# A change to a kernel

A Trainium2 kernel in raw Bass. Each change is traced through the code before it is run; then its result is given, and at the end why.

## The inputs

From the reference program:

~~~python
kernel_name = 'mk_vit_tower_cls_d2_tok_img1024_r4_d69e80'
~~~

The reference program's inputs, by name, type and shape:

~~~text
x: float32 [8, 512, 256, 4]
cls_tok: float32 [1, 1, 256]
L0_tok_weight: float32 [256, 4]
L0_tok_weighted_sum: float32 [256, 256]
L0_attn_sf_w: float32 [256, 256]
L0_attn_sf_b: float32 [256]
L0_attn_mask: float32 [256, 256]
L0_attn_wq: float32 [256, 256]
L0_attn_bq: float32 [256]
L0_attn_wk: float32 [256, 256]
L0_attn_bk: float32 [256]
L0_attn_wv: float32 [256, 256]
L0_attn_bv: float32 [256]
L0_attn_wo: float32 [256, 256]
L0_attn_bo: float32 [256]
L0_attn_ff1_w: float32 [1024, 256]
L0_attn_ff1_b: float32 [1024]
L0_attn_ff2_w: float32 [256, 1024]
L0_attn_ff2_b: float32 [256]
L0_attn_g1: float32 [256]
L0_attn_b1: float32 [256]
L0_attn_g2: float32 [256]
L0_attn_b2: float32 [256]
L0_attn_g3: float32 [256]
L0_attn_b3: float32 [256]
L0_ffn_w_gate: float32 [704, 256]
L0_ffn_w_up: float32 [704, 256]
L0_ffn_w_down: float32 [256, 704]
L1_attn_w_in: float32 [1024, 256]
L1_attn_b_in: float32 [1024]
L1_attn_w_conv: float32 [512, 1, 4]
L1_attn_b_conv: float32 [512]
L1_attn_w_xproj: float32 [32, 512]
L1_attn_w_dt: float32 [16, 512]
L1_attn_b_dt: float32 [16]
L1_attn_w_out: float32 [256, 512]
L1_ffn_W_qkv: float32 [256, 768]
L1_ffn_b_qkv: float32 [768]
L1_ffn_W_gate: float32 [256, 8]
L1_ffn_b_gate: float32 [8]
L1_ffn_W_experts: float32 [8, 256, 256]
L1_ffn_b_experts: float32 [8, 256]
~~~

## The kernel

This version passes the check below. Parts that the changes do not touch are left out, as marked.

~~~python
import concourse.bass as bass
from concourse import mybir
from contextlib import ExitStack
import numpy as np
FP32 = mybir.dt.float32
BF16 = mybir.dt.bfloat16
U32 = mybir.dt.uint32
ALU = mybir.AluOpType
ACT = mybir.ActivationFunctionType
AX = mybir.AxisListType.X
P = 128
B, S, D, DP1 = 8, 512, 256, 4
KD = D // P
NH, HD = 16, 16
# ... lines 15 to 19 left out
TB = S // P
# ... lines 21 to 39 left out
def past(eng, sem, value):
    if not isinstance(value, int) or value > 0:
        eng.wait_ge(sem, value)
class Chain:
    def __init__(self, eng, sem, base=0):
        self.eng, self.sem, self.base, self.n = eng, sem, base, 0
    def did(self, ins):
        ins.then_inc(self.sem, 1)
        self.n += 1
    def wait(self):
        self.eng.wait_ge(self.sem, self.base + self.n)
    def link(self, ins):
        self.did(ins)
        self.wait()
class Area:
# ... lines 55 to 57 left out
    def sb(self, name, shape, dt=FP32):
        return self.ctx.enter_context(self.nc.sbuf_tensor(f"{self.name}_{name}", shape, dt))
# ... lines 60 to 73 left out
class Ahead:
    def __init__(self, region, sem):
        self.region, self.sem, self.at, self.loads = region, sem, 0, []
    def take(self, *shape):
        n = int(np.prod(shape))
        view = self.region[:, self.at:self.at + n]
        self.at += n
        if len(shape) == 1:
            return view
        names = "abc"[:len(shape)]
        sizes = {m: shape[i] for i, m in enumerate(names)}
        return view.rearrange(f"p ({' '.join(names)}) -> p {' '.join(names)}", **sizes)
# ... lines 86 to 106 left out
def pass_constants(nc, env, io):
    a = Area(nc, "const")
    with a.ctx:
        s_in = a.sem("in")
        s_zero = a.sem("zero")
        block = a.block()
        @block.sync
        def _(sp):
            sp.dma_start(env.ident[:, :], io["ident"]).then_inc(s_in, 16)
            sp.dma_start(env.cols[:, :], io["cols"]).then_inc(s_in, 16)
            sp.wait_ge(s_zero, 1)
            sp.dma_start(env.h[0:B, 0, :], io["cls_tok"][0].to_broadcast([B, D])).then_inc(s_in, 16)
# ... lines 119 to 121 left out
        def _(dve):
            nc.vector.memset(env.h[:, 0, :], 0.0).then_inc(s_zero, 1)
# ... lines 124 to 126 left out
def pass_tokens(nc, env, io):
    a = Area(nc, "tok")
    KT = DP1 * KD
    ps = env.ps
    with a.ctx:
# ... lines 132 to 153 left out
        def _(sp):
            load_weight(sp, wsT[:, :, :], io["wsT"], s_w)
            sp.dma_start(wd[:, :, :], io["wdT"].rearrange("d o -> (d o)").rearrange("(a n) -> a n", a=1)
                         .to_broadcast([P, DP1 * D]).rearrange("p (d o) -> p d o", d=DP1)).then_inc(s_w, 16)
# ... lines 158 to 161 left out
            for s, u, n in tiles(sp):
                if known(s) == 0:
                    continue
                for half, used in enumerate((s_tok0, s_tok)):
                    if known(s) >= 3:
                        sp.wait_ge(used, s - 2)
                    ks = slice(half * KT // 2, (half + 1) * KT // 2)
                    sp.dma_start(xin[:, u, ks, :], io["xk"][s - 1, :, ks, :]).then_inc(s_xin[2 * half + u], 16)
# ... lines 170 to 228 left out
        def _(pool):
            pool.wait_ge(s_bc, 1)
            for s, u, n in tiles(pool):
# ... lines 232 to 240 left out
                ch.link(nc.gpsimd.tensor_tensor(t1[:, 3:4], t1[:, 2:3], env.eps[:, :], ALU.add))
# ... lines 242 to 245 left out
        def _(dve):
# ... lines 247 to 251 left out
            for k in range(KD):
                last = nc.vector.tensor_copy(b_rep[:, k, :], col(env, "b1", k).to_broadcast([P, P]))
# ... lines 254 to 261 left out
            for s, u, n in tiles(dve, 5):
                ch = Chain(dve, c_dve, s)
                if known(s) >= 1:
                    dve.wait_ge(s_h, s)
                ch.link(nc.vector.bn_stats(st[:, :], env.h[:, s, :]))
# ... lines 267 to 272 left out
                nc.vector.tensor_scalar(x0[:, u, :], env.h[:, s, :], mv[:, u, 0:1], rs[:, u, 0:1],
                                        ALU.subtract, ALU.mult).then_inc(s_x0, 1)
# ... lines 275 to 280 left out
class Norm:
# ... lines 282 to 304 left out
    def apply(self, dve, src, s, u, s_T):
# ... lines 306 to 308 left out
        self.nc.vector.tensor_scalar(self.z[:, u, :], src, self.mv[:, u, 0:1], self.rs[:, u:u + 1],
                                     ALU.subtract, ALU.mult).then_inc(self.s_z, 1)
QK_W = 4 * P
def pass_qkv(nc, env, io):
    a = Area(nc, "qkv")
    ps = env.ps
    with a.ctx:
# ... lines 316 to 322 left out
        rest = a.sb("rest", [P, 2, QK_W])
        parts = a.sb("parts", [P, 2, 3, QK_W], BF16)
        ln = Norm(nc, env, a)
        s_rep, s_pb, s_bias, s_fold, s_kbd = (a.sem(n) for n in ("rep", "pb", "bias", "fold", "kbd"))
        s_T, s_zT, s_qk, s_v, s_qkf, s_p0, s_rest, s_p1, s_p2, s_va, s_c, s_cls = (
            a.sem(n) for n in ("T", "zT", "qk", "v", "qkf", "p0", "rest", "p1", "p2", "va", "c", "cls"))
        s_out, s_vout, s_cout = a.sems("out", 2), a.sems("vout", 2), a.sems("cout", 2)
        s_took = a.sem("took")
# ... lines 331 to 334 left out
        def _(sp):
            def class_out(s, u):
                sp.wait_ge(s_cls, s)
                sp.sem_inc(s_took, 1)
                sp.dma_start(io["cls_w"][:, s - 1, :], cls_s[:, u, :]).then_inc(s_cout[u], 16)
            for s, u, n in tiles(sp, 5):
                sp.wait_ge(s_p2, s + 1)
                sp.dma_start(io["qk_parts"][:, :, :, s, :].rearrange("c m p t -> p (c m) t"),
                             parts[:, u, :, :].rearrange("p c (m t) -> p (c m) t", t=P)).then_inc(s_out[u], 16)
# ... lines 344 to 347 left out
            sp.wait_ge(s_out[0], 16 * ((NT + 1) // 2))
            sp.wait_ge(s_out[1], 16 * (NT // 2))
# ... lines 350 to 354 left out
        def _(pe):
# ... lines 356 to 389 left out
            def class_scores(s, u):
                pe.wait_ge(s_kbd, 1)
                pe.wait_ge(s_qkf, s + 1)
                if known(s) >= 3:
                    pe.wait_ge(s_cls, s - 2)
# ... lines 395 to 408 left out
        def _(act):
# ... lines 410 to 418 left out
            def take_qk(s, u, n):
# ... lines 420 to 431 left out
                if known(s) >= 2:
                    act.wait_ge(s_p2, s - 1)
                    act.wait_ge(s_out[u], 16 * n)
                nc.scalar.copy(parts[:, u, 0, :], qkf[:, u, :]).then_inc(s_p0, 1)
            def take_class(s, u, n):
# ... lines 437 to 439 left out
                nc.scalar.activation(cls_s[:, u, :], ps[0:NH, 6 + u, 0:P], ACT.Relu).then_inc(s_cls, 1)
# ... lines 441 to 450 left out
        def _(pool):
            def third(s, u):
                pool.wait_ge(s_p1, s + 1)
                nc.gpsimd.tensor_tensor(parts[:, u, 2, :], rest[:, u, :], parts[:, u, 1, :], ALU.subtract)\
# ... lines 455 to 462 left out
        def _(dve):
            for k in range(KD):
                last = nc.vector.tensor_copy(b_rep[:, k, :], col(env, "b2", k).to_broadcast([P, P]))
# ... lines 466 to 479 left out
            def split(s, u):
                dve.wait_ge(s_p0, s + 1)
                past(dve, s_p2, s - 1)
                nc.vector.tensor_tensor(rest[:, u, :], qkf[:, u, :], parts[:, u, 0, :], ALU.subtract).then_inc(s_rest, 1)
                dve.wait_ge(s_rest, s + 1)
                nc.vector.tensor_copy(parts[:, u, 1, :], rest[:, u, :]).then_inc(s_p1, 1)
# ... lines 486 to 510 left out
HG = 4
NG = NH // HG
HALF = NH // 2
PQ = (0, 0, 0, 1, 1, 2)
PK = (0, 1, 2, 0, 1, 0)
def load_half(sp, io, b, half, qs, ks, v, cls_w, sem):
    heads = slice(half * HALF, (half + 1) * HALF)
    for c in range(len(PQ)):
        for m, dst, part in ((half, qs, PQ[c]), (2 + half, ks, PK[c])):
# ... lines 520 to 525 left out
def pass_causal(nc, env, io):
    a = Area(nc, "causal")
    ps = env.ps
    R = HD * len(PQ)
    with a.ctx:
        qs = a.sb("qs", [R, 2, HALF, S], BF16)
        ks = a.sb("ks", [R, 2, HALF, S], BF16)
# ... lines 533 to 541 left out
        w = env.early[0][:, 0:HG * 2 * S].rearrange("p (j u t) -> p j u t", j=HG, u=2)
        ctx = a.sb("ctx", [P, 2, S])
        den = a.sb("den", [P, 2, TB, HG])
        s_w, s_z0, s_prod, s_c8, s_vps, s_vbd = (a.sem(n) for n in ("w", "z0", "prod", "c8", "vps", "vbd"))
        s_load = a.sems("load", 2)
        s_sc, s_relu, s_p = (a.sems(n, HG) for n in ("sc", "relu", "p"))
        s_pv, s_ctxs, s_t, s_o, c_dve = (a.sem(n) for n in ("pv", "ctxs", "t", "o", "c_dve"))
        block = a.block()
        STEPS = NG * TB
        @block.sync
        def _(sp):
# ... lines 553 to 556 left out
            for half in range(2):
                load_half(sp, io, 0, half, qs[:, half], ks[:, half], v[:, half], cls_w[:, half, :], s_load[half])
            env.ahead["mlp"].start(sp)
            with sp.Fori(1, B) as b:
                for half in range(2):
                    sp.wait_ge(s_pv, STEPS * (b - 1) + STEPS // 2 * (half + 1))
                    load_half(sp, io, b, half, qs[:, half], ks[:, half], v[:, half], cls_w[:, half, :], s_load[half])
        @block.tensor
        def _(pe):
# ... lines 566 to 573 left out
            def scores(b, g, kt):
                q = STEPS * b + TB * g + kt
                half, hh = g // 2, HG * (g % 2)
                if kt == 0 and g % 2 == 0:
                    pe.wait_ge(s_load[half], 16 * LOADS * (b + 1))
                for j in range(HG):
                    past(pe, s_p[j] if j % 2 else s_relu[j], q)
                    nc.tensor.matmul(ps[:, j, kt * P:S], ks[:, half, hh + j, kt * P:(kt + 1) * P],
                                     qs[:, half, hh + j, kt * P:S], start=True, stop=True).then_inc(s_sc[j], 1)
            def class_value(b, g):
                past(pe, s_ctxs, NG * b + g - 1)
                nc.tensor.matmul(ps[:, 4 + g % 2, :], vbd[:, HG * g:HG * (g + 1), :].rearrange("h a d -> h (a d)"),
                                 cls_w[:, g // 2, :], start=True, stop=False, skip_group_check=True)
            def values(b, g, kt):
                q = STEPS * b + TB * g + kt
                half, hh = g // 2, HG * (g % 2)
                bank = 4 + g % 2
                for j in range(HG):
                    pe.wait_ge(s_p[j], q + 1)
                    last = nc.tensor.matmul(ps[2 * HD * j:2 * HD * j + HD + 1, bank, kt * P:S],
                                            v[:, half, kt, (hh + j) * (HD + 1):(hh + j + 1) * (HD + 1)],
                                            w[:, j, kt % 2, 0:S - kt * P], start=False, stop=(kt == TB - 1),
                                            skip_group_check=True, tile_position=(0, 2 * HD * j))
                last.then_inc(s_pv, 1)
            def turn(b, g):
                n = NG * b + g
                pe.wait_ge(s_ctxs, n + 1)
                past(pe, s_o, n)
# ... lines 602 to 604 left out
                last.then_inc(s_t, 1)
            def batch(b, first=False):
                for g in range(NG):
                    for kt in range(TB):
# ... lines 609 to 614 left out
                        if g or kt:
                            values(b, g if kt else g - 1, kt - 1 if kt else TB - 1)
                        elif not first:
                            values(b - 1, NG - 1, TB - 1)
# ... lines 619 to 623 left out
            values(B - 1, NG - 1, TB - 1)
            turn(B - 1, NG - 1)
        @block.scalar
        def _(act):
            def weigh(b, g, kt):
                q = STEPS * b + TB * g + kt
                for j in (0, 2):
                    act.wait_ge(s_sc[j], q + 1)
                    past(act, s_pv, q - 1)
                    nc.scalar.activation(w[:, j, kt % 2, 0:S - kt * P], ps[:, j, kt * P:S], ACT.Relu).then_inc(s_relu[j], 1)
            def take(b, g):
                n = NG * b + g
                act.wait_ge(s_pv, TB * (n + 1))
                past(act, s_t, n - 1)
                nc.scalar.copy(ctx[:, g % 2, :], ps[:, 4 + g % 2, :]).then_inc(s_ctxs, 1)
            def batch(b, first=False):
                for g in range(NG):
                    for kt in range(TB):
                        weigh(b, g, kt)
                        if kt == 0:
                            if g:
                                take(b, g - 1)
                            elif not first:
                                take(b - 1, NG - 1)
# ... lines 648 to 650 left out
            take(B - 1, NG - 1)
        @block.gpsimd
        def _(pool):
            with pool.Fori(0, B) as b:
                for g in range(NG):
                    for kt in range(TB):
                        for j in (0, 2):
                            pool.wait_ge(s_relu[j], STEPS * b + TB * g + kt + 1)
                            nc.gpsimd.tensor_tensor(w[:, j, kt % 2, 0:P], w[:, j, kt % 2, 0:P], causal[:, 0:P],
                                                    ALU.mult).then_inc(s_p[j], 1)
        @block.vector
        def _(dve):
            ch = Chain(dve, c_dve)
            nc.vector.memset(vbd[:, :, :], 0.0)
            nc.vector.memset(env.o[:, 0, :], 0.0)
            ch.link(nc.vector.tensor_tensor(prod[:, :, :], env.qk0[:, 0:2, :], env.qk0[:, 2:4, :], ALU.mult))
            dve.sem_inc(s_prod, 1)
            dve.wait_ge(s_c8, 1)
            ch.link(nc.vector.tensor_scalar(c8[:, 0, :], ps[0:B, 6, 0:NH], 0.0, None, ALU.max))
            ch.link(nc.vector.tensor_scalar(c8[:, 1, :], c8[:, 0, :], 1e-9, None, ALU.add))
            ch.link(nc.vector.reciprocal(c8[:, 2, :], c8[:, 1, :]))
            ch.link(nc.vector.tensor_tensor(c8[:, 3, :], c8[:, 0, :], c8[:, 2, :], ALU.mult))
            dve.wait_ge(s_w, 64)
            nc.vector.tensor_tensor(env.o[0:B, 0, :].rearrange("p (h d) -> p h d", d=HD),
                                    v0[0:B, :].rearrange("p (h d) -> p h d", d=HD + 1)[:, :, 0:HD],
                                    c8[:, 3, :].rearrange("p (h a) -> p h a", a=1).to_broadcast([B, NH, HD]), ALU.mult)
# ... lines 677 to 680 left out
            def weigh(b, g, kt):
                q = STEPS * b + TB * g + kt
                for j in (1, 3):
                    dve.wait_ge(s_sc[j], q + 1)
                    past(dve, s_pv, q - 1)
                    nc.vector.scalar_tensor_tensor(w[:, j, kt % 2, 0:S - kt * P], ps[:, j, kt * P:S], 0.0,
                                                   causal[:, 0:S - kt * P], ALU.max, ALU.mult).then_inc(s_p[j], 1)
            def divide(b, g):
                n = NG * b + g
                dve.wait_ge(s_t, n + 1)
                sums = ps[:, 6, :].rearrange("p (t j d) -> p t j d", j=HG, d=2 * HD)
                ch = Chain(dve, c_dve, 5 + 2 * n)
                ch.link(nc.vector.tensor_scalar(den[:, 0, :, :], sums[:, :, :, HD:HD + 1].rearrange("p t j d -> p t (j d)"),
                                                1e-9, None, ALU.add))
                ch.link(nc.vector.reciprocal(den[:, 1, :, :], den[:, 0, :, :]))
                for t in range(TB):
                    o = env.o[:, 1 + TB * b + t, HG * HD * g:HG * HD * (g + 1)].rearrange("p (j d) -> p j d", d=HD)
                    last = nc.vector.tensor_tensor(o, sums[:, t, :, 0:HD],
                                                   den[:, 1, t, :].rearrange("p (j a) -> p j a", a=1)
                                                   .to_broadcast([P, HG, HD]), ALU.mult)
                last.then_inc(s_o, 1)
# ... lines 702 to 717 left out
class Quantizer:
    def __init__(self, ch, x, val, spacing, small):
# ... lines 720 to 722 left out
        self.ch, self.val, self.spacing = ch, val, spacing
        self.x_blocks, self.val_blocks = blocks(x), blocks(val)
        self.top, self.sc, self.ri, self.r1 = (small[:, i, 0:nb] for i in range(4))
        self.each = [v.rearrange("p (n a) -> p n a", a=1).to_broadcast([P, nb, BLK]) for v in (self.ri, self.sc)]
def round_blocks(nc, rows, done):
    for q in rows:
        q.ch.did(nc.vector.tensor_reduce(q.top, q.x_blocks, AX, ALU.max, apply_absolute_value=True))
# ... lines 730 to 750 left out
    for q, sem in zip(rows, done):
        q.ch.wait()
        nc.vector.tensor_tensor(q.val, q.val, q.spacing, ALU.subtract).then_inc(sem, 1)
RLINKS = 8
def pass_mlp(nc, env, io):
    a = Area(nc, "mlp")
    ps = env.ps
    KF = FF // P
    T_O, T_Z, X2, FA, FB, F2 = range(6)
    with a.ctx:
# ... lines 761 to 874 left out
        def _(dve):
# ... lines 876 to 893 left out
            def round_weights(n):
# ... lines 895 to 897 left out
                q = Quantizer(Chain(dve, c_w, RLINKS * n), piece, wv[:, :], wsp[:, :], w_small)
# ... lines 899 to 917 left out
def pass_fp4(nc, env, io):
    a = Area(nc, "fp4")
    ps = env.ps
    GW = I4 // 2
    T_Z, G0, U0, T_H, DN = 0, 1, 3, 5, 7
    with a.ctx:
# ... lines 924 to 1033 left out
        def _(pool):
# ... lines 1035 to 1040 left out
            def scale(s, u, rounded, val, small, free, out, done):
# ... lines 1042 to 1044 left out
                nc.gpsimd.tensor_tensor(blocks(out), blocks(val[:, u, :]),
                                        small[:, u, 1, :].rearrange("p (n a) -> p n a", a=1).to_broadcast([P, nb, BLK]),
# ... lines 1047 to 1065 left out
        def _(dve):
            nc.vector.memset(hq[:, I4:IP], 0.0)
            def row_z(s, u):
                dve.wait_ge(ln.s_z, s + 1)
                past(dve, s_zq, s - 1)
                return Quantizer(Chain(dve, c_z, RLINKS * s), ln.z[:, u, :], zv[:, u, :], zsp[:, u, :], z_small[:, u])
            def row_h(s, u):
                dve.wait_ge(s_hh, s + 1)
                past(dve, s_hq, s - 1)
                return Quantizer(Chain(dve, c_h, RLINKS * s), hh[:, u, :], hv[:, u, :], hsp[:, u, :], h_small[:, u])
# ... lines 1076 to 1096 left out
def pass_ssm_in(nc, env, io):
    a = Area(nc, "ssm")
    ps = env.ps
    X0, Z16, T0, PR = 0, 4, 5, 7
    H = DC - 1
    with a.ctx:
# ... lines 1103 to 1259 left out
        def _(dve):
# ... lines 1261 to 1271 left out
            def convolve(b):
                n = b + 1
                w = width(b)
                for m in range(MI):
                    ch = Chain(dve, c_dve, 4 + (DC - 1) * (MI * (n - 1) + m)) if w == S else None
# ... lines 1277 to 1282 left out
                    ch.link(nc.vector.tensor_scalar(cv[:, m, :], xb[:, m, 0:S], wc[0], None, ALU.mult))
                    for j in range(1, DC):
                        ins = nc.vector.scalar_tensor_tensor(cv[:, m, :], xb[:, m, j:j + S], wc[j], cv[:, m, :],
                                                             ALU.mult, ALU.add)
                        if j < DC - 1:
                            ch.link(ins)
# ... lines 1289 to 1293 left out
            ch = Chain(dve, c_dve)
# ... lines 1295 to 1297 left out
            dve.sem_inc(s_xb0, 1)
# ... lines 1299 to 1303 left out
def pass_scan(nc, env, io):
    a = Area(nc, "scan")
    ps = env.ps
    with a.ctx:
# ... lines 1308 to 1322 left out
        def _(act):
# ... lines 1324 to 1328 left out
            nc.scalar.activation(t[:, EX, :], t[:, ABS, :], ACT.Exp, scale=-1.0).then_inc(s_e, 1)
# ... lines 1330 to 1332 left out
            nc.scalar.activation(t[:, AA, :], t[:, M, :], ACT.Exp, scale=-1.0).then_inc(s_a, 1)
# ... lines 1334 to 1351 left out
        def _(dve):
            ch = Chain(dve, c_dve)
# ... lines 1354 to 1358 left out
            ch.link(nc.vector.tensor_scalar(t[:, U, :], x[:, DT_IN, :], b_dt[:, :], None, ALU.add))
            dve.wait_ge(s_l, 1)
            ch.link(nc.vector.scalar_tensor_tensor(t[:, DEL, :], t[:, U, :], 0.0, t[:, LN1, :], ALU.max, ALU.add))
            nc.vector.tensor_tensor(t[:, M, :], t[:, AABS, :], t[:, DEL, :], ALU.mult).then_inc(s_m, 1)
            ch.link(nc.vector.tensor_tensor(t[:, BX, :], x[:, B_IN, :], t[:, DEL, :], ALU.mult))
            ch.link(nc.vector.tensor_tensor(t[:, BX, :], t[:, BX, :], x[:, X_IN, :], ALU.mult))
            dve.wait_ge(s_a, 1)
            ch.link(nc.vector.tensor_tensor_scan(t[:, HS, :], t[:, AA, :], t[:, BX, :], 0.0, ALU.mult, ALU.add))
# ... lines 1367 to 1382 left out
def pass_moe(nc, env, io):
    a = Area(nc, "moe")
    ps = env.ps
    T_Z, QK, V, T_C, CS, E0, BE = 0, 1, 2, 3, 4, 5, 7
    with a.ctx:
# ... lines 1388 to 1394 left out
        rest = a.sb("rest", [P, 2, QK_W])
        parts = a.sb("parts", [P, 2, 3, QK_W], BF16)
# ... lines 1397 to 1404 left out
        s_T, s_zT, s_g, s_mx, s_ex, s_comb, s_qk, s_v, s_qkf, s_p0, s_rest, s_p1, s_p2, s_va, s_c, s_cs = (
            a.sem(n) for n in ("T", "zTs", "g", "mx", "ex", "comb", "qk", "vs", "qkfs", "p0", "rests", "p1", "p2", "va",
                               "c", "cs"))
        s_E, s_acc, s_TC, s_cT, s_be, s_beh, c_g = (a.sem(n) for n in ("E", "acc", "TC", "cTs", "be", "beh", "c_g"))
        s_out, s_vout = a.sems("out", 2), a.sems("vout", 2)
# ... lines 1410 to 1412 left out
        def _(sp):
            for s, u, n in tiles(sp, 5):
                sp.wait_ge(s_p2, s + 1)
                sp.dma_start(io["qk_parts"][:, :, :, s, :].rearrange("c m p t -> p (c m) t"),
                             parts[:, u, :, :].rearrange("p c (m t) -> p (c m) t", t=P)).then_inc(s_out[u], 16)
                sp.wait_ge(s_va, s + 1)
                sp.dma_start(io["v_all"][s], v[:, u, :, :].rearrange("p h d -> p (h d)")).then_inc(s_vout[u], 16)
            for u in range(2):
                sp.wait_ge(s_out[u], 16 * ((NT + 1 - u) // 2))
# ... lines 1422 to 1488 left out
        def _(act):
            act.wait_ge(s_fold, 1)
            def of(s, u, n):
                act.wait_ge(s_mx, s + 1)
                nc.scalar.activation(g[:, u, 1, :], g[:, u, 0, :], ACT.Exp, bias=g1[:, u, 0:1],
                                     accum_out=g1[:, u, 1:2]).then_inc(s_ex, 1)
                act.wait_ge(s_qk, s + 1)
                if known(s) >= 2:
                    act.wait_ge(s_p2, s - 1)
                    act.wait_ge(s_out[u], 16 * n)
# ... lines 1499 to 1508 left out
                nc.scalar.copy(parts[:, u, 0, :], qkf[:, u, :]).then_inc(s_p0, 1)
# ... lines 1510 to 1521 left out
        def _(pool):
            def third(s, u):
                pool.wait_ge(s_p1, s + 1)
                nc.gpsimd.tensor_tensor(parts[:, u, 2, :], rest[:, u, :], parts[:, u, 1, :], ALU.subtract)\
# ... lines 1526 to 1533 left out
        def _(dve):
# ... lines 1535 to 1539 left out
            def across(x):
                return x.rearrange("p (a j) -> p a j", a=1).to_broadcast([P, E, E])
            def down(x):
                return x.rearrange("p (i a) -> p i a", a=1).to_broadcast([P, E, E])
            def gate(s, u, n):
                ch = Chain(dve, c_g, GL * s)
                dve.wait_ge(s_v, s + 1)
                ch.link(nc.vector.tensor_tensor(g[:, u, 0, :], ps[:, V, D:D + E], b_g, ALU.add))
                nc.vector.tensor_reduce(g1[:, u, 0:1], g[:, u, 0, :], AX, ALU.max, negate=True).then_inc(s_mx, 1)
# ... lines 1549 to 1555 left out
                ch.link(nc.vector.reciprocal(g1[:, u, 2:3], g1[:, u, 1:2]))
                ch.link(nc.vector.tensor_scalar(g[:, u, 2, :], g[:, u, 1, :], g1[:, u, 2:3], None, ALU.mult))
                ch.link(nc.vector.tensor_tensor(rk[:, 0, :, :], across(g[:, u, 2, :]), down(g[:, u, 2, :]), ALU.is_gt))
                ch.link(nc.vector.tensor_tensor(rk[:, 1, :, :], across(g[:, u, 2, :]), down(g[:, u, 2, :]), ALU.is_equal))
                ch.link(nc.vector.tensor_tensor(rk[:, 2, :, :], rk[:, 1, :, :], lower, ALU.mult))
                ch.link(nc.vector.tensor_tensor(rk[:, 1, :, :], rk[:, 0, :, :], rk[:, 2, :, :], ALU.add))
                ch.link(nc.vector.tensor_reduce(rank[:, :], rk[:, 1, :, :], AX, ALU.add))
                ch.link(nc.vector.scalar_tensor_tensor(g[:, u, 3, :], rank[:, :], 1.5, g[:, u, 2, :], ALU.is_lt, ALU.mult))
                dve.sem_inc(s_comb, 1)
            def split(s, u):
                dve.wait_ge(s_p0, s + 1)
                nc.vector.tensor_tensor(rest[:, u, :], qkf[:, u, :], parts[:, u, 0, :], ALU.subtract).then_inc(s_rest, 1)
                dve.wait_ge(s_rest, s + 1)
                nc.vector.tensor_copy(parts[:, u, 1, :], rest[:, u, :]).then_inc(s_p1, 1)
            def keep_class():
# ... lines 1571 to 1573 left out
                for k in range(KD):
                    for w in range(2):
                        for t in range(TB):
                            last = nc.vector.tensor_tensor(
                                kq[:, k, :, w, :].rearrange("p (b t) h -> p b t h", t=TB)[:, :, t, :],
                                env.head_mask[:, k, :].rearrange("p (a h) -> p a h", a=1).to_broadcast([P, B, NH]),
                                env.qk0[:, 2 - 2 * w + k, :].rearrange("p (b a) -> p b a", a=1).to_broadcast([P, B, NH]),
                                ALU.mult)
                last.then_inc(s_kq, 1)
            def add_experts(s, u, pair):
                dve.wait_ge(s_E, 4 * s + pair + 1)
                for e in (2 * pair, 2 * pair + 1):
                    ins = nc.vector.scalar_tensor_tensor(env.h[:, s, :], ps[:, E0 + pair % 2, e % 2 * D:(e % 2 + 1) * D],
# ... lines 1587 to 1615 left out
MAXIMA = 4 * HALF
class Slot:
    def __init__(self, s, i=None):
        self.s, self.i = s, i
    def has(self, k):
        return self.i is not None or 0 <= self.s - k < UNITS
    def follows(self):
        return self.i is not None or self.s >= 3
    def n(self, k):
        return self.s - k if self.i is None else 4 * self.i + (self.s - k)
    def b(self, k):
        return (self.s - k) // 2 if self.i is None else 2 * self.i + (self.s - k) // 2
    def half(self, k):
        return (self.s - k) % 2
    def buf(self, k):
        return (self.s - k) % 4
    def turn(self, k):
        return (self.s - k) // 4 if self.i is None else self.i + (self.s - k) // 4
# ... lines 1634 to 1636 left out
    with eng.Fori(0, looped) as i:
        for s in range(4, 8):
            yield Slot(s, i)
    for s in range(4 + 4 * looped, UNITS + 2):
        yield Slot(s)
def pass_attend(nc, env, io):
    a = Area(nc, "attend")
    ps = env.ps
# ... lines 1645 to 1651 stand in the diff
        v = env.early[0][:, 0:4 * TB * VW].rearrange("p (a t f) -> p a t f", a=4, t=TB)
        w = env.x[:, 0:16, :].rearrange("p (j u a) d -> p j u (a d)", j=HG, u=2)
        vbd = env.x[0:HALF, 16:32, :].rearrange("p (b a) d -> p b (a d)", b=B)
        room = env.early[0][:, 4 * TB * VW:4 * TB * VW + 3 * S].rearrange("p (a t) -> p a t", t=S)
        vbdc = a.sb("vbdc", [HALF, 2, HALF * 2 * HD])
        v0 = a.sb("v0", [P, 2 * VW])
        own = a.sb("own", [HALF, HALF, HD + 1])
        pick = a.sb("pick", [P, B, HALF])
        prod = a.sb("prod", [P, KD, B])
        own_s = a.sb("own_s", [HALF, 2, B])
        mx = a.sb("mx", [P, TB, HALF])
        mm = a.sb("mm", [P, TB, HALF])
        side = a.sb("side", [P, TB, P])
        nparts = a.sb("nparts", [NR + HALF, 3, S], BF16)
        nrest = a.sb("nrest", [NR + HALF, S])
# ... lines 1667 to 1672 left out
        rc = a.sb("rc", [1, HALF])
        cls = a.sb("cls", [B, D])
        ctx, turned = room[:, 0:2, :], room[:, 2, :]
        den = a.sb("den", [P, TB, HG])
        o = a.sb("o", [P, 2, TB, HG * HD])
        s_w, s_one, s_prod, s_self, s_vb, s_vbd = (a.sem(n) for n in ("w", "one", "prods", "self", "vb", "vbds"))
        s_load, s_nmd = a.sems("load", 4), a.sems("nmd", 2)
        s_msc, s_mx, s_nm, s_A, s_AT, s_np, s_D1, s_P, s_ps, s_B, s_PT, s_C, s_t2, s_D, s_oc, s_oo = (
# ... lines 1681 to 1689 stand in the diff
        @block.sync
        def _(sp):
            sp.dma_start(v0[:, :], io["v_all"][0]).then_inc(s_w, 16)
            sp.dma_start(own[:, :, :], io["own"][0:HALF, 0:VW].rearrange("h (g d) -> h g d", d=HD + 1)).then_inc(s_w, 16)
            sp.dma_start(pick[:, :, :], io["row_pick"].rearrange("p (b h) -> p b h", h=NH)[:, :, 0:HALF]).then_inc(s_w, 16)
            def load(b, half, buf):
                for c in range(len(PQ)):
                    for m, dst, part in ((half, qs, PQ[c]), (2 + half, ks, PK[c])):
                        src = io["qk_parts"][part, m, :, bass.ds(1 + TB * b, TB), :].rearrange("(h d) n t -> d h (n t)", d=HD)
                        sp.dma_start(dst[HD * c:HD * (c + 1), buf, :, :], src).then_inc(s_load[buf], 16)
                sp.dma_start(v[:, buf, :, :], io["v_all"][bass.ds(1 + TB * b, TB), :, half * VW:(half + 1) * VW]
                             .rearrange("n p f -> p n f")).then_inc(s_load[buf], 16)
            def store(b):
                sp.wait_ge(s_o, NG * b + NG)
                sp.sem_inc(s_took, 1)
                sp.dma_start(io["out"][bass.ds(b, 1), 1:S + 1, :].rearrange("a (t p) d -> p (a t) d", p=P),
                             env.h[:, bass.ds(1 + TB * b, TB), :]).then_inc(s_out, 16)
            for n in range(4):
                load(n // 2, n % 2, n)
            for x in slots(sp, UNITS // 4 - 2):
                if x.has(1):
                    u = x.half(1)
                    sp.wait_ge(s_np, x.n(1) + 1)
                    past(sp, s_pv, STEPS * (x.n(1) - 1))
                    sp.sem_inc(s_took, 1)
                    for c in range(3):
                        sp.dma_start(qs[R + c:R + c + 1, x.buf(1), :, :], nparts[NR:NR + HALF, c, :]).then_inc(s_nmd[u], 16)
                    sp.dma_start(vbdc[:, u, :], vbd[:, bass.ds(x.b(1), 1), u * HALF * 2 * HD:(u + 1) * HALF * 2 * HD]
                                 .rearrange("h a f -> h (a f)")).then_inc(s_nmd[u], 16)
                if x.has(2) and (x.i is not None or x.s + 2 < UNITS):
                    sp.wait_ge(s_pv, STEPS * (x.n(2) + 1))
                    sp.sem_inc(s_took, 1)
                    load(x.b(-2), x.half(2), x.buf(2))
                if x.has(1):
                    sp.wait_ge(s_oc, x.n(1) + 1)
                    sp.sem_inc(s_took, 1)
                    sp.dma_start(io["o_cls"][bass.ds(x.b(1), 1), u * HALF * HD:(u + 1) * HALF * HD],
                                 oc[:, :, :].rearrange("p h d -> p (h d)")).then_inc(s_oo, 16)
                if x.follows() and x.half(3) == 1:
                    store(x.b(3))
            sp.wait_ge(s_oo, 16 * UNITS)
            sp.dma_start(cls[:, :], io["o_cls"]).then_inc(s_w, 16)
            store(B - 1)
            sp.wait_ge(s_cls, 1)
            sp.dma_start(io["out"][:, 0, :], env.h[0:B, 0, :]).then_inc(s_out, 16)
            sp.wait_ge(s_out, 16 * (B + 1))
        @block.tensor
        def _(pe):
            pe.wait_ge(s_prod, 1)
            for half in range(2):
                for m in range(KD):
                    last = nc.tensor.matmul(ps[0:HALF, MISC, half * B:(half + 1) * B],
                                            env.head_mask[:, m, half * HALF:(half + 1) * HALF], prod[:, m, :],
                                            start=(m == 0), stop=(m == KD - 1))
            last.then_inc(s_self, 1)
            pe.wait_ge(s_w, 48)
            for b in range(B):
                past(pe, s_vbd, b - 1)
                nc.tensor.matmul(ps[0:HALF, MX + b % 2, 0:2 * VW], pick[:, b, :], v0[:, :], start=True, stop=True)\
# ... lines 1749 to 1758 stand in the diff
                    if x.i is None and x.s == 2:
# ... lines 1760 to 1767 stand in the diff
                if kt == 0:
                    past(pe, s_ctxs, 2 * n + g)
                    nc.tensor.matmul(ps[:, CTX, :], vbdc[:, half, 2 * HD * HG * g:2 * HD * HG * (g + 1)],
                                     cw[:, half, :], start=True, stop=False, skip_group_check=True)
            def values(n, half, buf, k):
                g, kt = k // TB, k % TB
                for j in range(HG):
                    pe.wait_ge(s_p[j], STEPS * n + k + 1)
                    last = nc.tensor.matmul(ps[2 * HD * j:2 * HD * j + HD + 1, CTX, :],
                                            v[:, buf, kt, (HG * g + j) * (HD + 1):(HG * g + j + 1) * (HD + 1)],
                                            w[:, j, kt % 2, :], start=False, stop=(kt == TB - 1),
                                            skip_group_check=True, tile_position=(0, 2 * HD * j))
                last.then_inc(s_pv, 1)
            def turn(group, parity, before, count):
                pe.wait_ge(s_ctxs, group + 1)
                past(pe, before, count)
                for t in range(TB):
                    last = nc.tensor.transpose(ps[:, MISC, t * P:(t + 1) * P], ctx[:, parity, t * P:(t + 1) * P],
                                               env.ident[:, :])
# ... lines 1787 to 1793 stand in the diff
                    for t in range(TB):
                        last = nc.tensor.transpose(ps[:, MISC, t * P:(t + 1) * P], side[:, t, :], env.ident[:, :])
# ... lines 1796 to 1802 stand in the diff
                    for t in range(TB):
                        last = nc.tensor.transpose(ps[:, MISC, t * HALF:(t + 1) * HALF], pc[:, t * P:(t + 1) * P],
                                                   env.ident[0:HALF, 0:HALF])
                    last.then_inc(s_B, 1)
                if k == 5 and x.has(1):
                    pe.wait_ge(s_PT, c + 1)
                    pe.sem_inc(s_took, 1)
                    for t in range(TB):
                        last = nc.tensor.matmul(ps[0:HALF, MISC, 0:VW], pT[:, t, :], v[:, x.buf(1), t, :],
                                                start=(t == 0), stop=(t == TB - 1))
                    last.then_inc(s_C, 1)
                if k == 6 and x.has(2):
                    turn(2 * x.n(2), 0, *((s_t2, c + 1) if x.has(1) else (s_n, 2 * x.n(2))))
                if k == 7 and x.has(1):
                    pe.wait_ge(s_t2, c + 1)
                    past(pe, s_n, 2 * x.n(2) + 1)
                    pe.sem_inc(s_took, 1)
                    nc.tensor.matmul(ps[0:1, MISC, 0:VW], env.ones[0:HALF, 0:1], t1[:, 1, :, :].rearrange("h g d -> h (g d)"),
                                     start=True, stop=True).then_inc(s_D, 1)
# ... lines 1822 to 1838 stand in the diff
        @block.scalar
        def _(act):
            def take(group, parity):
                act.wait_ge(s_pv, TB * (group + 1))
                past(act, s_t, group - 1)
                nc.scalar.copy(ctx[:, parity, :], ps[:, CTX, :]).then_inc(s_ctxs, 1)
            for x in slots(act):
                c, u = x.n(1), x.half(1)
                for k in range(STEPS):
                    kt = k % TB
                    if x.has(2):
# ... lines 1850 to 1875 stand in the diff
                            .then_inc(s_PT, 1)
            take(2 * UNITS - 1, 1)
        @block.gpsimd
        def _(pool):
            def add(group, parity, b, g):
                pool.wait_ge(s_n, group + 1)
                pool.sem_inc(s_took, 1)
# ... lines 1883 to 1891 stand in the diff
                    add(2 * x.n(2), 0, x.b(2), 2 * x.half(2))
            end = Slot(UNITS - 1)
            add(2 * UNITS - 1, 1, end.b(0), 2 * end.half(0) + 1)
        @block.vector
        def _(dve):
            nc.vector.memset(side[:, :, :], 0.0)
            nc.vector.tensor_tensor(prod[:, :, :], env.qk0[:, 0:2, :], env.qk0[:, 2:4, :], ALU.mult).then_inc(s_prod, 1)
            dve.wait_ge(s_self, 1)
            nc.vector.tensor_copy(own_s[:, :, :].rearrange("h a b -> h (a b)"), ps[0:HALF, MISC, 0:2 * B])
            dve.wait_ge(s_w, 48)
            dve.wait_ge(s_zero, 1)
            for b in range(B):
                dve.wait_ge(s_vb, b + 1)
                for half in range(2):
                    last = nc.vector.tensor_tensor(
                        vbd[:, b, half * HALF * 2 * HD:(half + 1) * HALF * 2 * HD].rearrange("h (g d) -> h g d", d=2 * HD)[:, :, 0:HD + 1],
                        ps[0:HALF, MX + b % 2, half * VW:(half + 1) * VW].rearrange("p (h d) -> p h d", d=HD + 1),
                        own[:, :, :], ALU.mult)
                last.then_inc(s_vbd, 1)
            def largest(x):
                n = x.n(0)
                dve.wait_ge(s_mx, MAXIMA * (n + 1))
                past(dve, s_A, n)
                rows = bass.ds(TB * x.b(0), TB)
                at = x.half(0) * HALF
                env.take_wait_dve()
                nc.vector.tensor_tensor(mm[:, :, :], mx[:, :, :], env.cs[:, rows, at:at + HALF], ALU.max).then_inc(c_max, 1)
                dve.wait_ge(c_max, n + 1)
                env.take_wait_dve()
# ... lines 1921 to 1946 stand in the diff
                ch.link(nc.vector.tensor_tensor(t1[:, 0, :, :], ps[0:HALF, MISC, 0:VW].rearrange("p (h d) -> p h d", d=HD + 1),
                                                own[:, :, :], ALU.mult))
                own_v = vbd[:, bass.ds(x.b(1), 1), u * HALF * 2 * HD:(u + 1) * HALF * 2 * HD]\
                    .rearrange("p a (h d) -> p (a h) d", d=2 * HD)[:, :, 0:HD + 1]
                nc.vector.scalar_tensor_tensor(t1[:, 1, :, :], own_v, m1[:, 3:4], t1[:, 0, :, :],
# ... lines 1952 to 1958 stand in the diff
                ch.link(nc.vector.reciprocal(rc[:, :], row[:, :, HD:HD + 1].rearrange("p h a -> p (h a)")))
                nc.vector.tensor_tensor(oc[:, :, :], row[:, :, 0:HD],
                                        rc[:, :].rearrange("p (h a) -> p h a", a=1).to_broadcast([1, HALF, HD]),
                                        ALU.mult).then_inc(s_oc, 1)
            def divide(group, parity):
                dve.wait_ge(s_t, group + 1)
                past(dve, s_o, group - 1)
# ... lines 1966 to 1984 stand in the diff
                        class_own(x)
                    if k == 6 and x.has(2):
                        divide(2 * x.n(2), 0)
                if x.has(0):
                    largest(x)
                if x.has(1):
                    class_divide(x)
            divide(2 * UNITS - 1, 1)
            dve.wait_ge(s_w, 64)
            nc.vector.tensor_tensor(env.h[0:B, 0, :], env.h[0:B, 0, :], cls[:, :], ALU.add).then_inc(s_cls, 1)
# ... lines 1995 to 2013 left out
        env.ps = keep.ctx.enter_context(nc.psum_tensor("ps", [P, 8, 512], FP32))
# ... lines 2015 to 2117 left out
~~~

## The check

Each version is built for the chip and then run in the instruction-level simulator with its race detector on. The run must end, and the outputs must be finite and agree with the reference within bounds. A version can fail by a data race, a semaphore race, a deadlock, NaN or inf, wrong values, a read of memory that it has not written, or a refusal by the build. The simulator fills memory that was never written with NaN and refuses most reads of bytes that still belong to an earlier tile.

## Change 1, to the kernel above

~~~diff
--- before.py
+++ after.py
@@ -1645,7 +1645,8 @@
     R = HD * len(PQ)
     VW = HALF * (HD + 1)
     KR, NR, QR = 0, 32, 64
-    CTX, MISC, MX = 4, 5, 6
+    RING = 3
+    SC, MX, CTX, MISC = 0, RING, 2 * RING, 2 * RING + 1
     with a.ctx:
         qs = env.o.bitcast(BF16)[0:R + 3, 0:NT - 1, :].rearrange("p (a h) t -> p a h t", a=4)
         ks = a.sb("ks", [R + 3, 4, HALF, S], BF16)
@@ -1681,9 +1682,9 @@
             a.sem(n) for n in ("msc", "mxs", "nm", "A", "AT", "np", "D1", "P", "pss", "B", "PT", "C", "t2", "D",
                                "ocs", "oo"))
         s_sc, s_p = (a.sems(n, HG) for n in ("sc", "p"))
-        s_pv, s_ctxs, s_t, s_n, s_o, c_max, c_cls, c_div, s_cw, s_took, s_zero, s_cls, s_out = (
+        s_pv, s_ctxs, s_t, s_n, s_o, c_max, c_cls, c_div, s_cw, s_took, s_zero, s_cls, s_out, c_parts = (
             a.sem(n) for n in ("pv", "ctxs", "t", "n", "os", "c_max", "c_cls", "c_div", "cws", "took", "zero",
-                               "cls", "out"))
+                               "cls", "out", "c_parts"))
         block = a.block()
         STEPS = 2 * TB
         LOADED = 16 * (2 * len(PQ) + 1)
@@ -1749,10 +1750,11 @@
                     .then_inc(s_vb, 1)
             pe.wait_ge(s_vbd, B)
             def max_scores(x, h, t):
-                if h == 0 and t == 0:
+                i = TB * h + t
+                if i == 0:
                     pe.wait_ge(s_load[x.buf(0)], LOADED * (x.turn(0) + 1))
-                past(pe, s_mx, MAXIMA * x.n(0) + 4 * h + t - 1)
-                nc.tensor.matmul(ps[:, MX + t % 2, :], qs[0:R, x.buf(0), h, t * P:(t + 1) * P], ks[0:R, x.buf(0), h, :],
+                past(pe, s_mx, MAXIMA * x.n(0) + (i - RING + 1 if i >= RING else (-1, 0, 0)[i]))
+                nc.tensor.matmul(ps[:, MX + i % RING, :], qs[0:R, x.buf(0), h, t * P:(t + 1) * P], ks[0:R, x.buf(0), h, :],
                                  start=True, stop=True).then_inc(s_msc, 1)
             def scores(x, k, j):
                 if k == 0 and j == 0:
@@ -1760,8 +1762,12 @@
                         pe.wait_ge(s_one, 1)
                     pe.wait_ge(s_nmd[x.half(2)], 64 * (x.b(2) + 1))
                 g, kt = k // TB, k % TB
-                past(pe, s_p[j], STEPS * x.n(2) + k)
-                nc.tensor.matmul(ps[:, j, :], ks[:, x.buf(2), HG * g + j, kt * P:(kt + 1) * P],
+                i = HG * k + j
+                if i >= RING:
+                    pe.wait_ge(s_p[(i - RING) % HG], STEPS * x.n(2) + (i - RING) // HG + 1)
+                else:
+                    past(pe, s_p[(2, 3, 1)[i]], STEPS * x.n(2))
+                nc.tensor.matmul(ps[:, SC + i % RING, :], ks[:, x.buf(2), HG * g + j, kt * P:(kt + 1) * P],
                                  qs[:, x.buf(2), HG * g + j, :], start=True, stop=True).then_inc(s_sc[j], 1)
             def class_values(n, half, k):
                 g, kt = k // TB, k % TB
@@ -1787,7 +1793,7 @@
                 last.then_inc(s_t, 1)
             def side_work(x, k):
                 c = x.n(1)
-                if k == 0 and x.has(1):
+                if k == 1 and x.has(1):
                     pe.wait_ge(s_nm, c + 1)
                     past(pe, s_oc, c)
                     past(pe, s_n, 2 * x.n(2) - 1)
@@ -1796,7 +1802,7 @@
                     last.then_inc(s_A, 1)
                 if k == 2 and x.follows():
                     turn(2 * x.n(2) - 1, 1, *((s_AT, c + 1) if x.has(1) else (s_oc, UNITS)))
-                if k == 3 and x.has(1):
+                if k == 4 and x.has(1):
                     pe.wait_ge(s_P, c + 1)
                     past(pe, s_n, 2 * x.n(2))
                     pe.sem_inc(s_took, 1)
@@ -1822,17 +1828,18 @@
             for x in slots(pe):
                 for k in range(STEPS):
                     for j in range(HG):
-                        if j == 2:
+                        if j == 2 and k and x.has(2):
+                            class_values(x.n(2), x.half(2), k - 1)
+                        if j == 3:
+                            if k and x.has(2):
+                                values(x.n(2), x.half(2), x.buf(2), k - 1)
+                            if k == 0 and x.follows():
+                                values(x.n(3), x.half(3), x.buf(3), STEPS - 1)
                             side_work(x, k)
                         if x.has(0):
                             max_scores(x, k, j)
                         if x.has(2):
                             scores(x, k, j)
-                    if k and x.has(2):
-                        class_values(x.n(2), x.half(2), k - 1)
-                        values(x.n(2), x.half(2), x.buf(2), k - 1)
-                    if k == 0 and x.follows():
-                        values(x.n(3), x.half(3), x.buf(3), STEPS - 1)
             end = Slot(UNITS - 1)
             values(end.n(0), end.half(0), end.buf(0), STEPS - 1)
             turn(2 * UNITS - 1, 1, s_n, 2 * UNITS - 1)
@@ -1850,26 +1857,27 @@
                         q = STEPS * x.n(2) + k
                         past(act, s_pv, q - 1)
                         for j in range(HG):
+                            if j == 3 and k == 0 and x.follows():
+                                take(2 * x.n(2) - 1, 1)
+                            if j == 3 and k == 4:
+                                take(2 * x.n(2), 0)
                             act.wait_ge(s_sc[j], q + 1)
-                            nc.scalar.activation(w[:, j, kt % 2, :], ps[:, j, :], ACT.Exp).then_inc(s_p[j], 1)
-                    if k == 0 and x.follows():
-                        take(2 * x.n(2) - 1, 1)
-                    if k == 4 and x.has(2):
-                        take(2 * x.n(2), 0)
-                    if k == 0 and x.has(1):
+                            nc.scalar.activation(w[:, j, kt % 2, :], ps[:, SC + (HG * k + j) % RING, :], ACT.Exp)\
+                                .then_inc(s_p[j], 1)
+                    if k == 1 and x.has(1):
                         act.wait_ge(s_A, c + 1)
                         past(act, s_D1, c)
                         nc.scalar.copy(turned, ps[:, MISC, :]).then_inc(s_AT, 1)
                         act.wait_ge(s_AT, c + 1)
                         nc.scalar.activation(cw[:, u, :], turned[QR:QR + HALF, :], ACT.Exp).then_inc(s_cw, 1)
-                    if k == 2 and x.has(1):
+                    if k == 3 and x.has(1):
                         act.wait_ge(s_D1, c + 1)
                         past(act, s_B, c)
                         past(act, s_t2, c)
                         nc.scalar.activation(m1[:, 3:4], own_s[:, u, bass.ds(x.b(1), 1)], ACT.Exp, bias=m1[:, 2:3])\
                             .then_inc(s_ps, 1)
                         nc.scalar.activation(pc[:, :], turned[KR:KR + HALF, :], ACT.Exp, bias=m1[:, 2:3]).then_inc(s_P, 1)
-                    if k == 3 and x.has(1):
+                    if k == 4 and x.has(1):
                         act.wait_ge(s_B, c + 1)
                         past(act, s_C, c)
                         nc.scalar.copy(pT[:, :, :], ps[:, MISC, 0:TB * HALF].rearrange("p (t h) -> p t h", h=HALF))\
@@ -1883,9 +1891,27 @@
                 rows = bass.ds(1 + TB * b, TB)
                 hs = env.h[:, rows, HG * HD * g:HG * HD * (g + 1)]
                 nc.gpsimd.tensor_tensor(hs, hs, o[:, parity, :, :], ALU.add).then_inc(s_o, 1)
+            def parts(x):
+                c = x.n(1)
+                ch = Chain(pool, c_parts, 3 * c)
+                pool.wait_ge(s_AT, c + 1)
+                if x.i is not None or c >= 1:
+                    pool.wait_ge(s_nmd[1 - x.half(1)], 64 * (x.b(2) + 1))
+                pool.sem_inc(s_took, 1)
+                minus = turned[NR:NR + HALF, :]
+                rest, p = nrest[NR:NR + HALF, :], [nparts[NR:NR + HALF, i, :] for i in range(3)]
+                ch.link(nc.gpsimd.tensor_copy(p[0], minus))
+                ch.link(nc.gpsimd.tensor_tensor(rest, minus, p[0], ALU.subtract))
+                pool.sem_inc(s_took, 1)
+                ch.link(nc.gpsimd.tensor_copy(p[1], rest))
+                nc.gpsimd.tensor_tensor(p[2], rest, p[1], ALU.subtract).then_inc(s_np, 1)
+                pool.wait_ge(s_np, c + 1)
+                pool.sem_inc(s_took, 1)
             nc.gpsimd.memset(vbd[:, :, :], 0.0).then_inc(s_zero, 1)
             nc.gpsimd.memset(ks[R:R + 3, :, :, :], 1.0).then_inc(s_one, 1)
             for x in slots(pool):
+                if x.has(1):
+                    parts(x)
                 if x.follows():
                     add(2 * x.n(2) - 1, 1, x.b(3), 2 * x.half(3) + 1)
                 if x.has(2):
@@ -1921,26 +1947,18 @@
                 nc.vector.tensor_tensor(side[:, :, QR:QR + HALF], env.cs[:, rows, at:at + HALF], mm[:, :, :], ALU.subtract)
                 nc.vector.tensor_scalar(side[:, :, NR:NR + HALF], mm[:, :, :], -1.0, None, ALU.mult)
                 nc.vector.tensor_copy(side[:, :, KR:KR + HALF], env.cs[:, rows, NH + at:NH + at + HALF]).then_inc(s_nm, 1)
-            CL = 5 + 1 + 1
-            def parts(x):
+            CL = 2 + 1 + 1
+            def class_max(x):
                 c = x.n(1)
                 ch = Chain(dve, c_cls, CL * c)
                 dve.wait_ge(s_AT, c + 1)
-                if x.i is not None or c >= 1:
-                    dve.wait_ge(s_nmd[1 - x.half(1)], 64 * (x.b(2) + 1))
-                minus = turned[NR:NR + HALF, :]
-                rest, p = nrest[NR:NR + HALF, :], [nparts[NR:NR + HALF, i, :] for i in range(3)]
-                ch.link(nc.vector.tensor_copy(p[0], minus))
-                ch.link(nc.vector.tensor_tensor(rest, minus, p[0], ALU.subtract))
-                ch.link(nc.vector.tensor_copy(p[1], rest))
-                nc.vector.tensor_tensor(p[2], rest, p[1], ALU.subtract).then_inc(s_np, 1)
                 past(dve, s_P, c)
                 ch.link(nc.vector.reduce_max(m1[:, 0:1], turned[KR:KR + HALF, :], AX))
                 ch.link(nc.vector.tensor_tensor(m1[:, 1:2], m1[:, 0:1], own_s[:, x.half(1), bass.ds(x.b(1), 1)], ALU.max))
                 nc.vector.tensor_scalar(m1[:, 2:3], m1[:, 1:2], -1.0, None, ALU.mult).then_inc(s_D1, 1)
             def class_own(x):
                 c, u = x.n(1), x.half(1)
-                ch = Chain(dve, c_cls, CL * c + 5)
+                ch = Chain(dve, c_cls, CL * c + 2)
                 dve.wait_ge(s_C, c + 1)
                 dve.wait_ge(s_ps, c + 1)
                 past(dve, s_D, c)
@@ -1952,7 +1970,7 @@
                                                ALU.mult, ALU.add).then_inc(s_t2, 1)
             def class_divide(x):
                 c = x.n(1)
-                ch = Chain(dve, c_cls, CL * c + 6)
+                ch = Chain(dve, c_cls, CL * c + 3)
                 dve.wait_ge(s_D, c + 1)
                 past(dve, s_oo, 16 * c)
                 row = ps[0:1, MISC, 0:VW].rearrange("p (h d) -> p h d", d=HD + 1)
@@ -1966,19 +1984,18 @@
                 sums = ps[:, MISC, :].rearrange("p (t j d) -> p t j d", j=HG, d=2 * HD)
                 nc.vector.reciprocal(den[:, :, :], sums[:, :, :, HD:HD + 1].rearrange("p t j d -> p t (j d)")).then_inc(c_div, 1)
                 dve.wait_ge(c_div, group + 1)
-                for t in range(TB):
-                    last = nc.vector.tensor_tensor(o[:, parity, t, :].rearrange("p (j d) -> p j d", d=HD), sums[:, t, :, 0:HD],
-                                                   den[:, t, :].rearrange("p (j a) -> p j a", a=1)
-                                                   .to_broadcast([P, HG, HD]), ALU.mult)
-                last.then_inc(s_n, 1)
+                nc.vector.tensor_tensor(o[:, parity, :, :].rearrange("p t (j d) -> p t j d", d=HD), sums[:, :, :, 0:HD],
+                                        den[:, :, :].rearrange("p t (j a) -> p t j a", a=1)
+                                        .to_broadcast([P, TB, HG, HD]), ALU.mult).then_inc(s_n, 1)
             for x in slots(dve):
                 for k in range(STEPS):
                     if x.has(0):
                         for t in range(TB):
-                            dve.wait_ge(s_msc, MAXIMA * x.n(0) + 4 * k + t + 1)
-                            nc.vector.tensor_reduce(mx[:, t, k:k + 1], ps[:, MX + t % 2, :], AX, ALU.max).then_inc(s_mx, 1)
-                    if k == 1 and x.has(1):
-                        parts(x)
+                            dve.wait_ge(s_msc, MAXIMA * x.n(0) + TB * k + t + 1)
+                            nc.vector.tensor_reduce(mx[:, t, k:k + 1], ps[:, MX + (TB * k + t) % RING, :], AX, ALU.max)\
+                                .then_inc(s_mx, 1)
+                    if k == 2 and x.has(1):
+                        class_max(x)
                     if k == 2 and x.follows():
                         divide(2 * x.n(2) - 1, 1)
                     if k == 5 and x.has(1):
~~~

### Trace

1. Hunks in order.
- Constants: `RING = 3`; score banks 0-2, `MX` banks 3-5, `CTX` = 6, `MISC` = 7.
- New semaphore `c_parts`.
- `max_scores`: bank `MX + i % 3`, new `s_mx` wait.
- `scores`: bank `i % 3`, new `s_p` waits.
- `side_work`: first transposes move to k=1, `pc` transposes to k=4.
- PE loop: `class_values` at j=2; `values`, then `side_work`, at j=3.
- ACT: `take` moves before j=3; side steps move to k=1, 3, 4.
- Pool: gains `parts` (`turned`, `nrest`, `nparts`, `s_np`).
- DVE: keeps `class_max` at k=2, `CL` = 4; the multiplies of `divide` become one instruction; the reduces follow the ring.

Constants: TB=4, STEPS=8, HG=4, MAXIMA=32.

2. Banks. The highest is 7, inside `[P, 8, 512]`. The prologue uses `MX + b % 2` = 3, 4 on both PE and DVE, and `pe.wait_ge(s_vbd, B)` precedes the first `max_scores`.

3. Max ring. Reduce i leaves `s_mx` = 32n+i+1. i=3 waits 32n+1, the reduce of i=0 in the same bank; i=31 waits 32n+29 (i=28). At the unit boundary the last users are: bank 0 by i=30 (count 32n-1), bank 1 by i=31 (32n), bank 2 by i=29 (32n-2). The waits `(-1, 0, 0)` cover all three. The reader uses `(TB * k + t) % RING`, the same index.

4. Score ring. i=3 waits `s_p[0]` ≥ 8n+1, the Exp of i=0; i=4 waits `s_p[1]` ≥ 8n+1; i=31 waits `s_p[0]` ≥ 8n+8 (i=28). At the boundary bank 0 was last i=30 (j=2), bank 1 i=31 (j=3), bank 2 i=29 (j=1), which is `(2, 3, 1)`. `w[:, j, kt % 2]` stays behind `past(act, s_pv, q - 1)`, and `values(q-2)` is issued in step k-1, so no cycle arises there.

5. `CTX`. `class_values(k-1)` acts only at k=1 and k=5. k=1 waits `s_ctxs` ≥ 2n, given by `take(2n-1)` at ACT k=0, j=3, which needs `s_pv` ≥ 8n from `values(n-1, 7)` at PE k=0, j=3. That `values` is issued before `scores(0, 3)`, and `take` precedes the wait on `s_sc[3]`: acyclic. k=5 waits 2n+1, given by `take(2n)` at k=4, needing `s_pv` ≥ 8n+4 from `values(3)` at PE k=4, j=3. `take` now sits inside `x.has(2)`; `follows()` is s ≥ 3 and `has(2)` holds for s = 2..UNITS+1, so none is lost.

6. `MISC` order on PE in a middle slot (c = n(1), n(2) = c-1):
- k=1 transposes wait `s_nm`, `s_oc` ≥ c, `s_n` ≥ 2n(2)-1 (`divide(2n(2)-2)`, previous slot k=6). ACT copies at the end of k=1, raising `s_AT`.
- k=2 `turn` waits `s_AT` ≥ c+1; DVE `divide` at k=2 raises `s_n` to 2n(2).
- k=4 transposes wait `s_P` ≥ c+1 and `s_n` ≥ 2n(2); ACT copies to `pT` at k=4.
- k=5 waits `s_PT`; k=6 waits `s_t2`; k=7 waits `s_n` ≥ 2n(2)+1.
Each write follows the previous reader.

7. Cycles across engines? DVE `class_max` at k=2 comes after reduces that need PE `max_scores(2, 3)`, behind `turn`, which needs only ACT's `s_AT` and `s_ctxs`. ACT k=3 needs `s_D1`, already reachable. PE k=4 needs `s_P` from ACT's end of k=3, needing nothing later on PE than `scores(3, 3)`. PE k=5, j=3 needs `s_PT` from ACT's end of k=4. `class_own` at DVE k=5 needs `s_C`, issued before `max_scores(5, 3)`. No cycle on these four steps.

8. Pool and SP. `parts(c)` waits `s_AT` ≥ c+1 and `s_nmd[1-half]` ≥ 64(b(2)+1), the DMAs of unit c-1, issued by SP one slot earlier after `s_np` ≥ c and `s_pv` ≥ 8(c-2). The adds that follow `parts` in slot s feed DVE's `past(dve, s_o, group - 1)`: `divide(2n(2)-1)` needs `s_o` ≥ 2n(2)-2, the add of group 2n(2)-3, done in the previous Pool slot. `divide(2n(2))` at k=6 needs the first add of this slot, behind `parts(c)`, which needs only k=1 work. SP's `store` blocks after the `nparts` DMAs of its slot. Progress holds.

9. Chain counts. `c_parts`: three links per unit, base 3c. `c_cls`: two links in `class_max`, one in `class_own` (base +2), one in `class_divide` (base +3), total 4. All Pool operands are SBUF, partitions 32-39, start 32.

10. Who orders Pool's reads of `turned` before the next overwrite? Pool reads `minus` in its first two instructions of `parts(c)`. ACT overwrites `turned` for c+1 at k=1 of the next slot after `s_A` ≥ c+2 and `s_D1` ≥ c+1. In the passing code `s_D1` came from DVE after its own reads of `minus`; now it says nothing of Pool. Indirect path: in slot s+1, `n(2)` = c, and `scores(x, 0, 0)` waits `s_nmd[half(2)]` ≥ 64(b(2)+1), the DMAs of unit c, which SP issues after `s_np` ≥ c+1, raised by the last instruction of `parts(c)`, behind the three links. PE issues the `s_A` transposes at k=1, after that wait, and ACT waits for `s_A`. For c=0: overwrite in slot 2, where `has(2)` is true. Last: overwrite for c+1 = UNITS-1 in slot UNITS, `n(2)` = UNITS-2, also true. The `s_nmd` wait closes it.

11. `nrest`, `nparts` reuse. `pool.wait_ge(s_np, c + 1)` ends each `parts`; the DMA reads of unit c-1 are covered by the `s_nmd` wait. Count: four DMAs of 16 per unit and half. c=1: half(1)=1, `s_nmd[0]` ≥ 64, unit 0. c=2 (s=3): `s_nmd[1]` ≥ 64·(0+1), unit 1. Could a later increment meet it? The next on that semaphore is unit c+1, behind `s_np` ≥ c+2, so no.

12. `cw[:, u]`. ACT writes it at k=1 of slot s, u = half(1). The earlier readers are `class_values` of unit c-2 in slot s-1, k=1 and k=5; ACT has since waited on `s_sc` from later matmuls, and the Trainium skill page "TensorE: Matmul & The Clock Gate" states that matmuls end in program order. The write-to-read order: the printed `class_values` shows only the `s_ctxs` wait, but `take(2n-1)` is a later ACT instruction; any `s_cw` wait is not among the printed lines, and this relation is unchanged in kind since the write still lies a slot earlier.

13. `side` and `mx`. `largest` for unit n waits `s_A` ≥ n, raised at k=1 of the same slot, and `s_mx` ≥ 32(n+1). `m1[:, 2:3]`: `past(dve, s_P, c)` is kept; `class_own` waits `s_ps`. `pc` is guarded by `past(act, s_B, c)`. The waits removed from DVE (`s_nmd`) went to Pool with their data.

14. Merged `divide`. Shapes [128, 4, 4, 16] on all three operands, one PSUM input, partition plus three free dims; `s_n` rises once per group as before. The first slot with `follows()` false (s=2) skips `turn`; k=4 then waits `s_n` ≥ 0 and `s_P`, which follows `s_AT` through `s_D1`.

15. Weighing. Both rings, the chain bases and the `MISC` sequence agree with their readers, and no wait cycle appeared. The riskiest new access is Pool's read of `turned[NR:NR + HALF]` against ACT's next copy, closed by `pe.wait_ge(s_nmd[x.half(2)], 64 * (x.b(2) + 1))` ahead of `s_A`. The version should pass.

Verdict before the run: it passes the check (chance of passing: 77 in 100).

### Result

The version failed with a data race.

~~~text
RaceCondition: Serialization hazard (Pool instruction with Q7 core 2 reading SBUF partitions 32-47 then Pool instruction with Q7 core 0 reading SBUF partitions 32-47): the earlier instruction is Pool instruction #1163 and engine Pool is only synchronized with Pool instructions through #1162 when the current instruction issues; two Q7 cores both reading, or both writing, the same 16 SBUF partitions at the same time can corrupt data and hang the Pool engine (seen on trn2 hardware). Make the Pool engine wait for the earlier instruction's completion before it issues the current one.
Earlier instruction:
I-11062 :  PL TensorTensor out=[dt.float32@keep_h_set+256:[[8448, 128], [256, 4], [1, 64]]] in=[dt.float32@keep_h_set+256:[[8448, 128], [256, 4], [1, 64]], dt.float32@attend_o_set:[[512, 128], [1, 256]]] op=AluOpType.add  update:S[attend_os]++1
Current instruction:
I-11066 :  PL TensorCopy out=[dt.bfloat16@attend_nparts_set+49152:[[1536, 8], [1, 512]]] in=[dt.float32@keep_early0_set+208000:[[6400, 8], [1, 512]]]  update:S[attend_c_parts]++1
~~~

## Trying a fix

The earlier instruction, #1163, is the add of group 0: `hs` over 128 partitions from partition 0, so Q7 core 2 reads 32-47. The current one is the first `tensor_copy` of `parts`, whose input `minus` starts at partition 32, so core 0 reads 32-47. That add is issued in slot 2; `parts` opens slot 3 with waits on `s_AT` and `s_nmd` only, and neither follows the add. Pool is therefore synchronized through #1162 only. Placing `parts(x)` on Pool at the head of each slot set this off. A repair here can wait for the last add: the previous slot issued group 2*n(2)-2, which leaves `s_o` at 2*n(2)-1. Waiting inside `parts` spares the adds, which share one start. The opposite order already has `pool.wait_ge(s_np, c + 1)`, and both printed memsets use core 0 alone.

~~~diff
--- before.py
+++ after.py
@@ -1895,4 +1895,5 @@
                 c = x.n(1)
                 ch = Chain(pool, c_parts, 3 * c)
+                past(pool, s_o, 2 * x.n(2) - 1)
                 pool.wait_ge(s_AT, c + 1)
                 if x.i is not None or c >= 1:
~~~

Slots 1 and 2 give -1, so `past` emits nothing and no add is pending. Slot 3 waits for 1, exactly #1163, and looped slots follow the same count. All increments of `s_o` come from Pool adds; those counted precede the wait and the next follows it, so neither a new cycle nor a semaphore race arises. The ring, `MISC` and `CTX` orders recount cleanly. The remaining risk is a fault hidden behind this early stop, or the extra register-valued wait in the loop. Chance of passing: 84 in 100.

The patched version passed the check.

The pass confirms the diagnosis: the patch cures the fault under the race detector; the patched version was not run on a chip. It gives up only the overlap between the last `add` and the first copy of `parts`, and keeps the rest of the change. No other printed place needs the same wait. The forecast's "Slots 1 and 2 give -1" is wrong for slot 1, which gives -3; `past` emits nothing either way.

## Why change 1 failed

The deciding rule comes from the message: two Q7 cores must not both read, or both write, the same 16 partitions at once, even at different bytes. The hazard stands in the message as seen on trn2; a chip was not run. Before the change `parts` ran on DVE, so the Pool loop held only 128-partition adds, which give each core the same partitions every time.

The trace in hindsight. Step 9 stopped at legality: "All Pool operands are SBUF, partitions 32-39, start 32." That holds for `parts` alone: the adds cover partitions 0-127, and the two memsets start at 0 and 96. Steps 8, 10 and 11 traced Pool for progress and for byte reuse, but no step asked which Q7 cores the instruction before `parts` uses on those partitions.

The printed code hinted at the gap. `parts` ends with `pool.wait_ge(s_np, c + 1)`, which guards the step from `parts` to `add`, while in the failing version nothing on Pool waits on `s_o` for the step from `add` to `parts`. The Trainium skill page "GPSIMD Engine Reference" also warns that consecutive Pool instructions are no barrier between cores.

Step 8 miscounts once: "`divide(2n(2))` at k=6 needs the first add of this slot". It waits for `s_o` ≥ 2n(2)-1, which is reached by group 2n(2)-2, the last add of the previous slot. Progress still holds. Step 14 misnames slot 2, which is the last slot with `follows()` false, not the first; its conclusion stands. Step 15 named ACT's next copy of `turned` as the riskiest partner of Pool's new read, while that read failed against the preceding Pool `add`.

To carry over. When two Pool instructions have operands with different start partitions, and different cores would so both read, or both write, the same 16 partitions, check that the later one is issued only after a wait that covers the earlier one's completion or an explicit drain. Check both orders, including the one from the previous loop trip, even where the bytes differ and both only read.
